# A change to a kernel

A Trainium2 kernel in raw Bass. Each change is traced through the code before it is run; then its result is given, and at the end why.

## The inputs

From the reference program:

~~~python
kernel_name = 'mk_seq_preln_d1_jaxref_r8_2e1bd5'
_drawn_inputs = setup_inputs
def setup_inputs(seed: int=0):
    np.random.seed(seed)
    _w = jnp.asarray
    def _L0_attn_setup():
        import math
        import jax, jax.numpy as jnp
        import numpy as np
        H = 16
        EPS = 1e-06
        def _rmsnorm(x, w):
            xf = x.astype(jnp.float32)
            y = xf * jax.lax.rsqrt(jnp.mean(xf * xf, axis=-1, keepdims=True) + EPS)
            return (y * w).astype(x.dtype)
        key = jax.random.key(seed)
        ks = jax.random.split(key, 4)
        B, S, D = (4, 192, 256)
        return {'x': jax.random.normal(ks[0], (B, S, D), jnp.float32), 'w_qkv': jax.random.normal(ks[1], (D, 3 * D), jnp.float32) * (1.0 / math.sqrt(D)), 'b_qkv': jnp.zeros((3 * D,), jnp.float32), 'q_ln_w': jnp.ones((D,), jnp.float32), 'k_ln_w': jnp.ones((D,), jnp.float32), 'w_out': jax.random.normal(ks[2], (D, D), jnp.float32) * (1.0 / math.sqrt(D)), 'b_out': jnp.zeros((D,), jnp.float32)}
    _L0_attn_in = _L0_attn_setup()
    def _L0_ffn_setup():
        import jax, jax.numpy as jnp
        import numpy as np
        HIDDEN = 256
        INTER = 688
        LUT_SIZE = 16
        def _ghost_linear(x, idx, lut):
            w = lut[idx]
            return jnp.einsum('bsh,oh->bso', x, w)
        key = jax.random.key(seed)
        k_x, k_lut, k_g, k_u, k_d = jax.random.split(key, 5)
        x = jax.random.normal(k_x, (2, 512, HIDDEN), dtype=jnp.float32)
        lut = jax.random.normal(k_lut, (LUT_SIZE,), dtype=jnp.float32) * 0.02
        gate_idx = jax.random.randint(k_g, (INTER, HIDDEN), 0, LUT_SIZE, dtype=jnp.int32)
        up_idx = jax.random.randint(k_u, (INTER, HIDDEN), 0, LUT_SIZE, dtype=jnp.int32)
        down_idx = jax.random.randint(k_d, (HIDDEN, INTER), 0, LUT_SIZE, dtype=jnp.int32)
        return {'x': x, 'lut': lut, 'gate_idx': gate_idx, 'up_idx': up_idx, 'down_idx': down_idx}
    _L0_ffn_in = _L0_ffn_setup()
    _d = {'L0_attn_x': _L0_attn_in['x'], 'L0_attn_w_qkv': _L0_attn_in['w_qkv'], 'L0_attn_b_qkv': _L0_attn_in['b_qkv'], 'L0_attn_q_ln_w': _L0_attn_in['q_ln_w'], 'L0_attn_k_ln_w': _L0_attn_in['k_ln_w'], 'L0_attn_w_out': _L0_attn_in['w_out'], 'L0_attn_b_out': _L0_attn_in['b_out'], 'L0_ffn_lut': _L0_ffn_in['lut'], 'L0_ffn_gate_idx': _L0_ffn_in['gate_idx'], 'L0_ffn_up_idx': _L0_ffn_in['up_idx'], 'L0_ffn_down_idx': _L0_ffn_in['down_idx']}
    _x0 = _d['L0_attn_x']
    _d['L0_attn_x'] = jax.random.normal(jax.random.fold_in(jax.random.key(seed), 1), (4, 1024, 256), dtype=_x0.dtype)
    del _x0
    return _d
def setup_inputs(seed=0):
    import zlib
    import numpy as np
    out = dict(_drawn_inputs(seed))
    spreads = {'L0_attn_b_qkv': (0.0, 0.1),
     'L0_attn_q_ln_w': (1.0, 0.6),
     'L0_attn_k_ln_w': (1.0, 0.587),
     'L0_attn_b_out': (0.0, 0.1)}
    factors = {}
    for name, (base, spread) in spreads.items():
        noise = np.random.default_rng([zlib.crc32(name.encode()), seed]).standard_normal(out[name].shape)
        drawn = base * np.exp(spread * noise) if base else spread * noise
        out[name] = jnp.asarray(drawn.astype(out[name].dtype))
    for name, factor in factors.items():
        out[name] = (out[name] * factor).astype(out[name].dtype)
    return out
~~~

## The kernel

This version passes the check below. Parts that the changes do not touch are left out, as marked.

~~~python
import struct
from contextlib import ExitStack
import concourse.bass as bass
from concourse import mybir
F32 = mybir.dt.float32
F32R = mybir.dt.float32r
BF16 = mybir.dt.bfloat16
I32 = mybir.dt.int32
ALU = mybir.AluOpType
ACT = mybir.ActivationFunctionType
AX_X = mybir.AxisListType.X
P = 128
# ... lines 13 to 16 left out
class Tally:
    def __init__(self, eng):
        self.eng, self.seen = eng, {}
    def __call__(self, sem, by=1):
        name = sem.name
        self.seen[name] = (sem, self.seen.get(name, (sem, 0))[1] + by)
        return self.seen[name][1]
    def count(self, sem):
        return self.seen.get(sem.name, (sem, 0))[1]
    def settle(self):
        self.eng.drain()
        for sem, n in self.seen.values():
            self.eng.sem_inc(sem, -n)
        self.seen = {}
def layer_kernel(nc, x, w_qkv, b_qkv, q_ln_w, k_ln_w, w_out, b_out, lut, gate_idx, up_idx, down_idx, out):
    B, S, D = x.shape
# ... lines 33 to 36 left out
    KD = D // P
    RT = S // P
    GH = 4
    NG = H // GH
    QC = 256
# ... lines 42 to 45 left out
    KROWS = NTERM * HD
    SROWS = KROWS + 3
    OC = (INTER + P - 1) // P
    OCP = OC * P
    LAST = INTER - (OC - 1) * P
# ... lines 51 to 54 left out
    assert S == 4 * D and NCH % (B - 1) == 0 and RT == 8 and KD == 2 and D == 256
    CH = 512
    NCHUNK = B * S // CH
    TC = CH // P
    UNITS = [(qc, kt) for qc in range(NQC) for kt in range(2 * qc + 2)]
    NU = len(UNITS)
    CHUNK_END = {UNITS.index((qc, 2 * qc + 1)): qc for qc in range(NQC)}
# ... lines 62 to 79 left out
    FILL_LEAD = 6
    def fill_unit(group, f):
        return NU * (group - 1) - FILL_LEAD + f * NU // NF
    def fills_of(u, nxt):
        groups = range(1, NG + 2 if nxt else NG)
# ... lines 85 to 105 stand in the diff
        for g in range(NG):
            for l, qc in CHUNK_END.items():
                u = NU * g + l + (4 if qc == NQC - 2 else 3)
                if u < NG * NU:
                    jobs[u].append(("C", g, qc))
# ... lines 111 to 120 stand in the diff
            jobs[g0 + u].append(job)
# ... lines 122 to 135 stand in the diff
                  for carry, nxt in ((False, True), (True, True), (True, False))}
    with ExitStack() as ctx:
        def sb(name, shape, dt=F32):
# ... lines 139 to 144 left out
        wqkv = sb("wqkv", [P, KD, 3 * D])
        wout = sb("wout", [P, KD, D])
        lnw = sb("lnw", [P, 2 * D])
        bias = sb("bias", [3, 4 * D], BF16)
        ones3 = sb("ones3", [3, P], BF16)
        lut_sb = sb("lut_sb", [P, NLUT])
        xin = sb("xin", [P, RT, D])
        xn = sb("xn", [P, 2, D])
        xnT = sb("xnT", [P, KD, S])
        stats = sb("stats", [P, RT, 6])
        mv = sb("mv", [P, RT, 2])
        var = sb("var", [P, RT])
        rstd = sb("rstd", [P, RT])
        minus_half = sb("minus_half", [P, RT])
        ss = sb("ss", [P, 2, 2])
# ... lines 160 to 163 left out
        mdiag = sb("mdiag", [P, GH * RT])
        mfull = sb("mfull", [P, GH * RT])
        mrow = sb("mrow", [P, GH * RT])
        mrest = sb("mrest", [P, 2, GH * RT])
        mcut = sb("mcut", [P, 3, GH * RT], BF16)
# ... lines 169 to 171 left out
        attn = sb("attn", [P, RT, D])
# ... lines 173 to 178 left out
        with ExitStack() as attention:
            def sba(name, shape, dt=F32):
                return attention.enter_context(nc.sbuf_tensor(name, shape, dt))
            sqj = sba("sqj", [P, 2, D], BF16)
            qkraw = sba("qkraw", [P, 2, 2 * D])
# ... lines 184 to 197 left out
        sc = ctx.enter_context(nc.psum_tensor("sc", [P, 2, GH, QC], F32))
        mx = ctx.enter_context(nc.psum_tensor("mx", [P, 2, BANK], F32))
        ov = ctx.enter_context(nc.psum_tensor("ov", [P, BANK], F32))
# ... lines 201 to 204 left out
        class Banks:
            def __init__(self):
                self.turn, self.turns = 0, None
            def of(self, *use):
                if self.turns is None:
                    k = self.turn % len(PROLOGUE)
                    self.turn += 1
                    return k, PROLOGUE[k]
                k = self.turns[use]
                return k, RING[k]
        bias_in, consts_in, weights_in, x_in = sem("bias_in"), sem("consts_in"), sem("weights_in"), sem("x_in")
# ... lines 216 to 221 left out
        bank_free = [sem(f"bank_free{i}") for i in range(4)]
        misc_act, misc_dve = sem("misc_act"), sem("misc_dve")
        var_ready, rstd_ready = sem("var_ready"), sem("rstd_ready")
        ss_ready, rs_ready, qkn_ready = sem("ss_ready"), sem("rs_ready"), sem("qkn_ready")
# ... lines 226 to 252 left out
        x2f = xin[:, :, :].rearrange("p (c t) d -> p c t d", c=2)
# ... lines 254 to 264 left out
        YB = [mx[:, 0, :], mx[:, 1, :]]
        TB = [ov[:, :], ms[:, :]]
        block = ctx.enter_context(nc.Block())
        @block.sync
        def _(sp):
# ... lines 270 to 272 left out
            sp.dma_start(xin[:, :, :], x_rows[0]).then_inc(x_in, 16)
            sp.dma_start(wqkv[:, :, :], w_qkv.rearrange("(k p) n -> p k n", p=P)).then_inc(weights_in, 16)
            sp.wait_ge(bias_cut_ready, 1)
            for i in range(3):
                sp.dma_start(bias[i:i + 1, :], bias_cut[i:i + 1, i, :]).then_inc(bias_placed, 16)
# ... lines 278 to 309 left out
            def body(b, carry, nxt):
                if nxt:
                    sp.wait_ge(xin_used, n(xin_used))
                    sp.dma_start(xin[:, :, :], x_rows[b + 1]).then_inc(x_in, 16)
# ... lines 314 to 350 left out
            for c in range(2):
                sp.wait_ge(f_x2_used, n(f_x2_used))
                sp.dma_start(x2f[:, c], x2_dram[c * CH:(c + 1) * CH, :].rearrange("(t p) d -> p t d", p=P)
                             ).then_inc(f_x2_in[c], 16)
            n.settle()
            def ffn_pair(i, more):
                for c in range(2):
                    r0 = (2 * i + c) * CH
                    for t in range(TC):
                        sp.wait_ge(f_out_ready, n(f_out_ready))
                        sp.dma_start(out_flat[bass.ds(r0 + t * P, P), :], yt[:, t % 2, :]).then_inc(f_stored[t % 2], 16)
                    if more:
                        sp.wait_ge(f_x2_used, n(f_x2_used))
                        sp.dma_start(x2f[:, c], x2_dram[bass.ds(r0 + 2 * CH, CH), :].rearrange("(t p) d -> p t d", p=P)
# ... lines 365 to 370 left out
        def _(pool):
# ... lines 372 to 384 left out
            pool.drain().then_inc(made, 1)
            def last_part(t):
                pool.wait_ge(p2_ready, n(p2_ready))
                r = rest[:, t % 2, :].rearrange("p (a r) -> p a r", a=4)
                cols = slice(t * P, (t + 1) * P)
                nc.gpsimd.tensor_tensor(parts[:, 2, :, cols], r, parts[:, 1, :, cols],
                                        ALU.subtract).then_inc(rest_free, 1)
                if t % (RT // 2) == RT // 2 - 1:
                    pool.drain().then_inc(parts_ready, 1)
            def roots_of_rows(m):
                pool.wait_ge(var_ready, n(var_ready))
                nc.gpsimd.tensor_tensor(rstd[:, 0:m], var[:, 0:m], minus_half[:, 0:m], ALU.pow).then_inc(rstd_ready, 1)
            def roots_of_qk(t):
                pool.wait_ge(ss_ready, n(ss_ready))
                nc.gpsimd.tensor_scalar(sse[:, t % 2, :], ss[:, t % 2, :], D * 1e-6, None, ALU.add).then_inc(pool_self, 1)
                pool.wait_ge(pool_self, n(pool_self))
                nc.gpsimd.tensor_tensor(rs[:, t % 2, :], sse[:, t % 2, :], minus_half[:, 0:2],
# ... lines 402 to 412 stand in the diff
            nc.gpsimd.memset(wlook[:, :], 0.0)
            n.settle()
            def body(b, carry, nxt):
                jobs = place_jobs(carry, nxt)
                step = 0
                for u in range(NG * NU):
                    l = u % NU
                    if is_diag(l):
                        pool.wait_ge(exp_diag, n(exp_diag))
# ... lines 422 to 433 stand in the diff
                        pool.wait_ge(picked_ready, n(picked_ready))
                        w = wlook[:, bass.ds((b * LUTB + i) * BANK, BANK)]
                        nc.gpsimd.tensor_tensor(w, w, picked[:, step % 2, :], ALU.add).then_inc(picked_free, 1)
                        step += 1
# ... lines 438 to 442 left out
            pool.drain().then_inc(lut_done, 1)
            roots_of_rows(TC)
            n.settle()
            with pool.Fori(0, NCHUNK // 2 - 1) as i:
                roots_of_rows(TC)
                roots_of_rows(TC)
                n.settle()
            roots_of_rows(TC)
# ... lines 451 to 458 stand in the diff
                nc.scalar.copy(xnT[:, :, t * P:(t + 1) * P],
                               m[:, 0:D].rearrange("p (k r) -> p k r", k=KD)).then_inc(bank_free[k], 1)
            def v_part(t):
                act.wait_ge(misc_act, n(misc_act))
# ... lines 463 to 476 stand in the diff
                nc.scalar.copy(parts[:, 0, :, t * P:(t + 1) * P],
                               m.rearrange("p (a r) -> p a r", a=4)).then_inc(p1_ready, 1)
            def second_part(t):
                act.wait_ge(r1_ready, n(r1_ready))
                nc.scalar.copy(parts[:, 1, :, t * P:(t + 1) * P],
                               rest[:, t % 2, :].rearrange("p (a r) -> p a r", a=4)).then_inc(p2_ready, 1)
            banks = Banks()
            IDX = [(src, oc * P, min(P, INTER - oc * P), D) for src in (gate_idx, up_idx) for oc in range(OC)]
            IDX += [(down_idx, hb * P, P, INTER) for hb in range(KD)]
            def load_indices(m):
                src, r0, rows, wide = IDX[m]
                if m >= 2:
                    act.wait_ge(idx_used, n(idx_used))
                act.dma_start(idx_i[0:rows, m % 2, 0:wide], src[r0:r0 + rows, :]).then_inc(idx_in[m % 2], 16)
# ... lines 491 to 504 stand in the diff
            banks.turns = START_TURNS
            for t in range(EARLY_V):
                v_part(t)
            n.settle()
            def body(b, carry, nxt):
                jobs = place_jobs(carry, nxt)
                banks.turns = BODY_TURNS[carry, nxt]
                def out_chunk(u):
                    act.wait_ge(av_done, u + 1)
                    c = u // NU * NQC + CHUNK_END[u % NU]
                    nc.scalar.copy(oT[:, c % 2, :], ov[:, 0:QC]).then_inc(oT_ready, 1)
                def job_part(job):
                    kind = job[0]
                    if kind == "V":
# ... lines 519 to 526 stand in the diff
                        act.wait_ge(misc_act, n(misc_act))
                        k, m = banks.of(*job)
                        nc.scalar.copy(attnT[:, :, :, :].rearrange("p t k r -> p (t k r)"), m).then_inc(bank_free[k], 1)
                for u in range(NG * NU):
                    l = u % NU
                    if u >= 2:
                        if (l - 2) % NU in CHUNK_END:
# ... lines 534 to 541 left out
                    for job in jobs.get(u - 2, []):
                        if job[0] == "T":
                            second_part(job[1])
                    for job in jobs.get(u - 1, []):
                        job_part(job)
                for job in jobs[NG * NU - 1]:
                    job_part(job)
                out_chunk(NG * NU - 1)
                for job in [] if nxt else TAIL:
                    job_part(job)
# ... lines 552 to 556 left out
            def x_high(c, p):
                act.wait_ge(f_tr_ready, n(f_tr_ready))
                nc.scalar.copy(xTh[:, c, :, 2 * p * P:2 * (p + 1) * P].rearrange("p k (t r) -> p t k r", t=2),
# ... lines 560 to 562 left out
            nc.scalar.copy(whi[:, :], wlook[:, :]).then_inc(f_w_hi, 1)
# ... lines 564 to 578 left out
        def _(dve):
# ... lines 580 to 583 left out
            def signal(s):
                nc.vector.engine_nop().then_inc(s, 1)
            banks = Banks()
            nc.vector.memset(ones3[:, :], 1.0)
# ... lines 588 to 590 left out
            nc.vector.tensor_tensor(bias_rest[:, :], bias_row[:, :], bias_cut[:, 0, :], ALU.subtract)
            own()
            nc.vector.tensor_copy(bias_cut[:, 1, :], bias_rest[:, :])
# ... lines 594 to 612 stand in the diff
                dve.wait_ge(xn_free, n(xn_free))
                normed(xn[:, t % 2, :], xin[:, t, :], t).then_inc(xn_ready, 1)
                if t == RT - 1:
                    signal(xin_used)
            def qk_norm(t):
                dve.wait_ge(rs_ready, n(rs_ready))
                for i in range(2):
                    last = nc.vector.scalar_tensor_tensor(
                        out=qkn[:, i * D:(i + 1) * D], in0=qkraw[:, t % 2, i * D:(i + 1) * D],
                        scalar=rs[:, t % 2, i:i + 1], in1=lnw[:, i * D:(i + 1) * D], op0=ALU.mult, op1=ALU.mult)
                last.then_inc(qkn_ready, 1)
            def t_part(t):
                dve.wait_ge(rest_free, n(rest_free))
                dve.wait_ge(p1_ready, n(p1_ready))
                k, m = banks.of("T", t)
                nc.vector.tensor_tensor(rest[:, t % 2, :].rearrange("p (a r) -> p a r", a=4),
# ... lines 629 to 636 stand in the diff
                h, pieces = f // len(FILLS), FILLS[f % len(FILLS)]
                for qt, k0, w, col, diag in pieces:
                    src = m[:, col:col + w]
                    at = slice(h * RT + qt, h * RT + qt + 1)
                    if diag:
                        last = nc.vector.tensor_tensor_reduce(
                            out=maxj[:, k, col:col + w], in0=src, in1=causal[:, BANK - w:], scale=1.0, scalar=LEAST,
                            op0=ALU.add, op1=ALU.max, accum_out=mdiag[:, at])
                    else:
                        last = nc.vector.reduce_max(mfull[:, at], src, AX_X)
                last.then_inc(bank_free[k], 1)
# ... lines 648 to 661 left out
            def n_part(group):
                dve.wait_ge(misc_dve, n(misc_dve))
                k, m = banks.of("N", group)
                nc.vector.tensor_copy(mcutT[0:96, :], m[0:96, 0:P // 2].bitcast(BF16)).then_inc(bank_free[k], 1)
# ... lines 666 to 687 stand in the diff
                nc.vector.memset(ks[g][KROWS:SROWS, :, :].rearrange("p h s -> p (h s)").bitcast(F32), TWO_ONES)
            for c in [k * OCP for k in range(2 * KD)]:
                nc.vector.memset(idxT[:, c + INTER:c + OCP], -1.0)
            nc.vector.memset(idxT[:, DOWN0 + (OC - 1) * D:], -1.0)
            own()
            IDX = []
            for src_col in (0, UP0):
                for oc in range(OC):
                    rows = P if oc < OC - 1 else LAST
                    IDX.append((rows, [(src_col + k * OCP + oc * P, rows, P, k) for k in range(KD)]))
            for hb in range(KD):
                IDX.append((P, [(DOWN0 + oc * D + hb * P, P, P if oc < OC - 1 else LAST, oc) for oc in range(OC)]))
            seq = 0
            for m, (rows, blocks) in enumerate(IDX):
                wide = INTER if m >= 2 * OC else D
                dve.wait_ge(idx_in[m % 2], n(idx_in[m % 2], 16))
                nc.vector.tensor_copy(idx_bf[0:rows, 0:wide], idx_i[0:rows, m % 2, 0:wide]).then_inc(idx_cast, 1)
                if m + 2 < len(IDX):
                    signal(idx_used)
                for col, cols, prt, k in blocks:
                    seq += 1
                    dve.wait_ge(idx_bank, seq)
                    last = nc.vector.tensor_copy(idxT[0:prt, col:col + cols],
                                                 PROLOGUE[seq % 2][0:prt, 0:cols // 2].bitcast(BF16))
                    last.then_inc(idx_bank_free, 1)
            banks.turns = START_TURNS
# ... lines 714 to 723 left out
            def body(b, carry, nxt):
                jobs = place_jobs(carry, nxt)
                banks.turns = BODY_TURNS[carry, nxt]
                step = 0
                def job_part(job):
# ... lines 729 to 734 stand in the diff
                        g, qc = job[1:3]
                        dve.wait_ge(misc_dve, n(misc_dve))
                        k, m = banks.of(*job)
                        o = m[:, 0:2 * P].rearrange("p (t h c) -> p t h c", t=2, h=GH)
                        nc.vector.reciprocal(rden[:, qc % 2, :, :], o[:, :, :, HD])
                        own()
                        nc.vector.tensor_tensor(
                            attn[:, 2 * qc:2 * qc + 2, g * GH * HD:(g + 1) * GH * HD].rearrange("p t (h c) -> p t h c", h=GH),
                            o[:, :, :, 0:HD], rden[:, qc % 2, :, :].unsqueeze(3).broadcast_to([P, 2, GH, HD]),
                            ALU.mult).then_inc(bank_free[k], 1)
                    elif kind == "OP":
                        t = job[1]
                        dve.wait_ge(x2_stored[t % 2], n(x2_stored[t % 2], 16))
                        dve.wait_ge(xres_in[t % 2], n(xres_in[t % 2], 16))
                        dve.wait_ge(misc_dve, n(misc_dve))
                        k, m = banks.of(*job)
                        nc.vector.tensor_tensor(x2t[:, t % 2, :], m[:, 0:D], xres[:, t % 2, :],
                                                ALU.add).then_inc(bank_free[k], 1)
                        signal(x2_ready)
                for u in range(NG * NU):
# ... lines 755 to 769 stand in the diff
                    if nxt and l in LUT_UNITS:
                        i, j = step % LUTB, step // LUTB
                        dve.wait_ge(picked_free, n(picked_free))
                        nc.vector.tensor_scalar(picked[:, step % 2, :], idxT[:, bass.ds((b * LUTB + i) * BANK, BANK)],
                                                float(j), lut_sb[:, j:j + 1], ALU.is_equal,
                                                ALU.mult).then_inc(picked_ready, 1)
                        step += 1
                for job in jobs[NG * NU - 1] + ([] if nxt else TAIL):
                    job_part(job)
# ... lines 779 to 785 left out
            dve.wait_ge(lut_done, 1)
            signal(stacks_read)
            signal(f_x2_used)
# ... lines 789 to 795 stand in the diff
                    normed(xnf[:, t, :], x2f[:, c, t, :], t).then_inc(f_xn_ready, 1)
            def x_low(c, p):
                dve.wait_ge(f_xhi_ready, n(f_xhi_ready))
# ... lines 799 to 812 left out
            def ffn_pair(more):
                for c in range(2):
# ... lines 815 to 829 left out
                    for t in range(TC):
                        dve.wait_ge(f_stored[t % 2], n(f_stored[t % 2], 16))
                        dve.wait_ge(f_y_ready, n(f_y_ready))
                        nc.vector.tensor_tensor(yt[:, t % 2, :], YB[t % 2][:, 0:D], x2f[:, c, t, :],
                                                ALU.add).then_inc(f_y_free, 1)
                        signal(f_out_ready)
                    if more:
                        signal(f_x2_used)
# ... lines 838 to 844 left out
        def _(pe):
            n = Tally(pe)
            banks, reads = Banks(), {}
            def take(*use):
                k, m = banks.of(*use)
                pe.wait_ge(bank_free[k], n(bank_free[k]))
                reads[use] = k, n.count(bank_free[k]) + 1
                return m
            def evacuated(*use):
                k, count = reads[use]
                pe.wait_ge(bank_free[k], count)
            def transpose_rows(t):
                m = take("X", t)
                pe.wait_ge(xn_ready, n(xn_ready))
# ... lines 859 to 878 stand in the diff
                for a in range(4):
                    last = nc.tensor.transpose(m[:, a * P:(a + 1) * P], qkn[:, a * P:(a + 1) * P], ident[:, :])
                last.then_inc(misc_act, 1)
            def fill(group, f):
                m = take("fill", group, f)
                g = group % NG
                h, pieces = f // len(FILLS), FILLS[f % len(FILLS)]
                for qt, k0, w, col, _ in pieces:
                    last = nc.tensor.matmul(m[:, col:col + w], qs[g][0:KROWS, h, qt * P:(qt + 1) * P],
                                            ks[g][0:KROWS, h, k0:k0 + w], start=True, stop=True)
                last.then_inc(fill_ready, 1)
            def transpose_maxima(group):
                m = take("N", group)
# ... lines 892 to 894 left out
            def scores(g, l, u):
# ... lines 896 to 900 left out
                for h in range(GH):
                    last = nc.tensor.matmul(sc[:, u % 2, h, 0:w], ks[g][0:SROWS, h, kt * P:(kt + 1) * P],
                                            qs[g][0:SROWS, h, q0:q0 + w], start=True, stop=True)
                last.then_inc(sc_ready, 1)
            for k in range(4):
                pe.sem_inc(bank_free[k], 1)
# ... lines 907 to 916 stand in the diff
                pe.wait_ge(idx_cast, m + 1)
                blocks = KD if m < 2 * OC else OC
                rows = LAST if m < 2 * OC and m % OC == OC - 1 else P
                for kb in range(blocks):
# ... lines 921 to 924 left out
                    nc.tensor.transpose(PROLOGUE[seq % 2][0:cols, 0:rows // 2].bitcast(BF16),
                                        idx_bf[0:rows, kb * P:kb * P + cols], identb[0:rows, 0:rows]).then_inc(idx_bank, 1)
            pe.wait_ge(idx_bank_free, seq)
            pe.wait_ge(stack_ready[0], n(stack_ready[0], 2 * NTERM * 16))
            banks.turns = START_TURNS
            for f in range(NF):
# ... lines 931 to 937 stand in the diff
            evacuated("V", EARLY_V - 1)
            scores(0, 0, 0)
            scores(0, 1, 1)
            n.settle()
            def body(b, carry, nxt):
# ... lines 943 to 956 stand in the diff
                        transpose_qk(job[1])
                    elif kind == "N":
                        transpose_maxima(job[1])
                    elif kind == "C":
                        g, qc = job[1:3]
                        m = take(*job)
                        if (g, qc) == (NG - 1, NQC - 1):
                            pe.wait_ge(oT_ready, n(oT_ready))
                        for i in range(2):
                            last = nc.tensor.transpose(m[:, i * P:(i + 1) * P],
                                                       oT[:, (g * NQC + qc) % 2, i * P:(i + 1) * P], ident[:, :])
                        last.then_inc(misc_dve, 1)
                    elif kind == "OT":
                        evacuated("C", NG - 1, *job[1:])
                        m = take(*job)
                        for i in range(2):
                            for k in range(KD):
                                last = nc.tensor.transpose(m[:, (i * KD + k) * P:(i * KD + k + 1) * P],
                                                           attn[:, 2 * job[1] + i, k * P:(k + 1) * P], ident[:, :])
                        last.then_inc(misc_act, 1)
                    elif kind == "OP":
                        evacuated("OT", job[1] // 2, *job[2:])
                        m = take(*job)
                        nc.tensor.matmul(m[:, 0:D], ones3[:, :], bias[:, 3 * D:], start=True, stop=False)
                        for k in range(KD):
                            last = nc.tensor.matmul(m[:, 0:D], attnT[:, job[1] % 2, k, :], wout[:, k, :],
                                                    start=False, stop=k == KD - 1)
                        last.then_inc(misc_dve, 1)
                for u in range(total):
                    g, l = divmod(u, NU)
                    fills = fills_of(u, nxt)
                    def some_fills(k):
                        for _ in range(min(k, len(fills))):
                            group, f = fills.pop(0)
# ... lines 991 to 993 left out
                    some_fills(1)
# ... lines 995 to 997 left out
                    if u + 2 < total:
                        scores((u + 2) // NU, (u + 2) % NU, u + 2)
# ... lines 1000 to 1006 stand in the diff
                    if is_diag(l):
                        pe.wait_ge(masked, n(masked))
                    qc, kt = UNITS[l]
# ... lines 1010 to 1012 left out
                    for h in range(GH):
                        last = nc.tensor.matmul(ov[32 * h:32 * (h + 1), QC - w:QC],
                                                vaug[:, kt, g * GH + h, :], probs[:, u % 2, h, 0:w],
                                                start=kt == 0, stop=kt == 2 * qc + 1)
                        if h == 0 and l == NU - 3:
                            last.then_inc(stack_free, 1)
                    last.then_inc(av_done, 1)
                    some_fills(len(fills))
                for job in [] if nxt else TAIL:
                    job_part(job)
                if nxt:
                    evacuated("V", EARLY_V - 1)
# ... lines 1025 to 1029 left out
            for k in range(NRING):
                pe.wait_ge(bank_free[k], 1)
            def transpose_pair(c, p):
                for i in range(2):
                    t = 2 * p + i
                    pe.wait_ge(f_xn_ready, n(f_xn_ready))
                    for k in range(KD):
                        last = nc.tensor.transpose(TB[p][:, (i * KD + k) * P:(i * KD + k + 1) * P],
                                                   xnf[:, t, k * P:(k + 1) * P], ident[:, :])
                last.then_inc(f_tr_ready, 1)
# ... lines 1040 to 1048 left out
            def ffn_pair(more):
                for c in range(2):
                    ahead = more or c == 0
                    for oc in range(OC):
                        pe.wait_ge(f_gu_free, n(f_gu_free))
                        for col0, dst in ((0, GB[oc % 2]), (UP0, UB[oc % 2])):
                            terms = [(k, wh, xh) for k in range(KD) for wh, xh in ((1, 1), (0, 1), (1, 0))]
                            for i, (k, wh, xh) in enumerate(terms):
                                last = nc.tensor.matmul(dst, weight(col0 + k * OCP + oc * P, P, wh), (xTh if xh else xTl)[:, c, k, :],
                                                        start=i == 0, stop=i == len(terms) - 1)
                        last.then_inc(f_gu_ready, 1)
                        if ahead and oc in (1, 3):
                            transpose_pair(1 - c, oc // 2)
                    for p in range(TC // 2):
                        for pieces in (range(OC - 1), range(OC - 1, OC)):
                            for i in range(2):
# ... lines 1065 to 1067 left out
                                for oc in pieces:
                                    if t == 0:
                                        pe.wait_ge(f_h_ready, n(f_h_ready))
                                    for j, (hh, wh) in enumerate(((1, 1), (0, 1), (1, 0))):
                                        last = nc.tensor.matmul(YB[i][:, 0:D], (hhi if hh else hlo)[:, oc, t * P:(t + 1) * P],
                                                                weight(DOWN0 + oc * D, D, wh), start=oc == 0 and j == 0,
                                                                stop=oc == OC - 1 and j == 2)
                                if OC - 1 in pieces:
                                    last.then_inc(f_y_ready, 1)
# ... lines 1077 to 1084 left out
def kernel(**inputs):
# ... lines 1086 to 1091 left out
    for name in _INS:
        a = _np.ascontiguousarray(inputs[name])
        arrays[f"in_{name}_dram"] = a
        args.append(nc.dram_tensor(f"in_{name}_dram", a.shape, _mybir.dt.from_np(a.dtype), kind="ExternalInput").ap())
    shape = inputs['L0_attn_x'].shape
    args.append(nc.dram_tensor("out_0_dram", shape, _mybir.dt.float32, kind="ExternalOutput").ap())
# ... lines 1098 to 1100 left out
~~~

## The check

Each version is built for the chip and then run in the instruction-level simulator with its race detector on. The run must end, and the outputs must be finite and agree with the reference within bounds. A version can fail by a data race, a semaphore race, a deadlock, NaN or inf, wrong values, a read of memory that it has not written, or a refusal by the build. The simulator fills memory that was never written with NaN and refuses most reads of bytes that still belong to an earlier tile. The race detector takes semaphore waits and drains, with what follows from them, as order. Queue order serves between TensorE's matmuls and transposes, except in the row-tile case below; on another engine it does not order a compute instruction's write after an earlier compute instruction's read, whatever the distance. It also counts as data races, when nothing orders them, two engines on one PSUM bank and 32-partition quadrant, reads included; two matmuls from different row tiles of one tiling mode into one bank and quadrant; and two Pool instructions in which different Q7 cores both read or both write the same 16 partitions, the cores being counted from each operand's start partition. A wait on an engine's compute instruction covers its earlier compute instructions. Most reads of SBUF or PSUM bytes last written under another tensor's name are refused, padding included.

## Change 1, to the kernel above

~~~diff
--- before.py
+++ after.py
@@ -85,21 +85,19 @@
         return [(g, f) for g in groups for f in range(NF) if fill_unit(g, f) == u]
     EARLY = [f for f in range(NF) if fill_unit(1, f) < 0]
     CUT_UNIT = NU - FILL_LEAD - 1
-    ORDER = []
-    for t in range(RT + 1):
-        if t < RT:
-            ORDER += [("X", t), ("QK", t)]
-        if t:
-            ORDER.append(("T", t - 1))
-    STATS_UNIT = 4
+    STEPS = []
+    for t in range(RT):
+        STEPS.append([("X", t)] + ([("T", t - 2)] if t >= 2 else []))
+        STEPS.append([("Q", t)])
+        STEPS.append([("K", t)] + ([("R", t - 1)] if t >= 1 else []))
+    STEPS += [[("T", RT - 2)], [("R", RT - 1)], [], [("T", RT - 1)]]
+    STATS_UNITS = [2, 3, 4, 5]
     EARLY_V = 2
     LUT_UNITS = [l for l in range(NU) if not is_diag((l + 1) % NU)]
     assert len(LUT_UNITS) * NG == NLUT * LUTB
     TAIL = [("C", NG - 1, NQC - 1), ("OT", 3), ("OP", 6), ("OP", 7)]
     def place_jobs(carry, nxt):
         jobs = {u: [] for u in range(NG * NU)}
-        for t, u in zip(range(EARLY_V, RT), [1, 3, 6, 9, 11, 13], strict=True):
-            jobs[u].append(("V", t))
         if carry:
             for u, job in zip([0, 2, 5, 7], TAIL, strict=True):
                 jobs[u].append(job + ("before",))
@@ -111,10 +109,12 @@
             if g < NG - 1 or nxt:
                 jobs[NU * g + CUT_UNIT + 1].append(("N", (g + 1) % NG))
         if nxt:
-            free = [u for u in range(STATS_UNIT + 4, 3 * NU - FILL_LEAD - 8) if not jobs[u]]
-            for u, job in zip(free, ORDER, strict=False):
-                jobs[u].append(job)
-            assert len(free) >= len(ORDER)
+            free = [u for u in range(STATS_UNITS[-1] + 4, 3 * NU - FILL_LEAD - 7) if not jobs[u]]
+            for u, step in zip(free, STEPS, strict=False):
+                jobs[u] += step
+            assert len(free) >= len(STEPS)
+        for t, u in zip(range(EARLY_V, RT), [1, 3, 6, 8, 14, 15], strict=True):
+            jobs[u].append(("V", t))
         g0 = (NG - 1) * NU
         for u, job in [(5, ("OT", 0)), (6, ("OP", 0)), (7, ("OP", 1)), (9, ("OT", 1)), (10, ("OP", 2)),
                        (11, ("OP", 3)), (16, ("OT", 2)), (17, ("OP", 4)), (18, ("OP", 5))]:
@@ -122,14 +122,13 @@
         if nxt:
             jobs[g0 + 13].append(("V", 0))
             jobs[g0 + 19].append(("V", 1))
-        assert all(len(j) == 1 for j in jobs.values() if j)
         return jobs
     NRING = 3
     def turns(uses):
         return {use: i % NRING for i, use in enumerate(uses)}
     def unit_uses(u, carry, nxt):
         fills = [("fill", g, f) for g, f in fills_of(u, nxt)]
-        return fills[:1] + place_jobs(carry, nxt)[u] + fills[1:]
+        return fills[:1] + [job for job in place_jobs(carry, nxt)[u] if job[0] != "R"] + fills[1:]
     START_TURNS = turns([("fill", 0, f) for f in range(NF)] + [("N", 0)] + [("V", t) for t in range(EARLY_V)]
                         + [("fill", 1, f) for f in EARLY])
     BODY_TURNS = {(carry, nxt): turns([use for u in range(NG * NU) for use in unit_uses(u, carry, nxt)] + TAIL)
@@ -402,11 +401,12 @@
                                         ALU.pow).then_inc(rs_ready, 1)
             pool.sem_inc(pool_self, -3)
             roots_of_rows(RT)
-            for kind, t in ORDER:
-                if kind == "QK":
-                    roots_of_qk(t)
-                elif kind == "T":
-                    last_part(t)
+            for step in STEPS:
+                for kind, t in step:
+                    if kind == "K":
+                        roots_of_qk(t)
+                    elif kind == "T":
+                        last_part(t)
             nc.gpsimd.memset(vaug[:, :, :, :].rearrange("p t h c -> p (t h c)"), 0.0).then_inc(pool_self, 1)
             pool.wait_ge(pool_self, n(pool_self))
             nc.gpsimd.memset(vaug[:, :, :, HD:HD + 1], 1.0).then_inc(vaug_made, 1)
@@ -422,12 +422,13 @@
                         p = probs[:, u % 2, :, 0:P]
                         nc.gpsimd.affine_select(out=p, in_=p, compare_op=ALU.is_ge, fill=0.0, base=0,
                                                 pattern=[[0, GH], [1, P]], channel_multiplier=-1).then_inc(masked, 1)
-                    for job in jobs[u - 1] if u else []:
+                    for job in jobs.get(u - 2, []):
                         if job[0] == "T":
                             last_part(job[1])
-                        elif job[0] == "QK":
+                    for job in jobs.get(u - 1, []):
+                        if job[0] == "K":
                             roots_of_qk(job[1])
-                    if nxt and u == STATS_UNIT + 1:
+                    if nxt and u == STATS_UNITS[-1] + 1:
                         roots_of_rows(RT)
                     if nxt and l in LUT_UNITS:
                         i = step % LUTB
@@ -451,8 +452,6 @@
         @block.scalar
         def _(act):
             n = Tally(act)
-            def signal(s):
-                act.drain().then_inc(s, 1)
             def x_part(t):
                 act.wait_ge(misc_act, n(misc_act))
                 k, m = banks.of("X", t)
@@ -463,14 +462,13 @@
                 k, m = banks.of("V", t)
                 nc.scalar.copy(vaug[:, t, :, 0:HD],
                                m[:, 0:D].rearrange("p (h c) -> p h c", h=H)).then_inc(bank_free[k], 1)
-            def qk_part(t):
+            def qk_part(i, t):
                 act.wait_ge(misc_act, n(misc_act))
-                k, m = banks.of("QK", t)
-                nc.scalar.copy(qkraw[:, t % 2, :], m)
-                nc.scalar.activation(sqj[:, 0, :], m[:, 0:D], ACT.Square, accum_out=ss[:, t % 2, 0:1])
-                nc.scalar.activation(sqj[:, 1, :], m[:, D:], ACT.Square,
-                                     accum_out=ss[:, t % 2, 1:2]).then_inc(ss_ready, 1)
-                signal(bank_free[k])
+                k, m = banks.of("QK"[i], t)
+                last = nc.scalar.activation(sqj[:, i, :], m[:, 0:D], ACT.Square, accum_out=ss[:, t % 2, i:i + 1])
+                if i == 1:
+                    last.then_inc(ss_ready, 1)
+                nc.scalar.copy(qkraw[:, t % 2, i * D:(i + 1) * D], m[:, 0:D]).then_inc(bank_free[k], 1)
             def t_part(t):
                 act.wait_ge(misc_act, n(misc_act))
                 k, m = banks.of("T", t)
@@ -491,14 +489,18 @@
             load_indices(0)
             load_indices(1)
             act.wait_ge(made, 1)
-            for kind, t in ORDER:
-                if kind == "X":
-                    x_part(t)
-                elif kind == "QK":
-                    qk_part(t)
-                else:
-                    t_part(t)
-                    second_part(t)
+            for i, step in enumerate(STEPS):
+                for kind, t in step:
+                    if kind == "X":
+                        x_part(t)
+                    elif kind in "QK":
+                        qk_part("QK".index(kind), t)
+                    elif kind == "T":
+                        t_part(t)
+                for kind, t in STEPS[i - 1] if i else []:
+                    if kind == "T":
+                        second_part(t)
+            second_part(RT - 1)
             for m in range(2, len(IDX)):
                 load_indices(m)
             act.wait_ge(vaug_made, 1)
@@ -519,8 +521,8 @@
                         v_part(job[1])
                     elif kind == "X":
                         x_part(job[1])
-                    elif kind == "QK":
-                        qk_part(job[1])
+                    elif kind in "QK":
+                        qk_part("QK".index(kind), job[1])
                     elif kind == "T":
                         t_part(job[1])
                     elif kind == "OT":
@@ -594,19 +596,21 @@
             own()
             nc.vector.tensor_tensor(bias_cut[:, 2, :], bias_rest[:, :], bias_cut[:, 1, :],
                                     ALU.subtract).then_inc(bias_cut_ready, 1)
-            def row_stats(rows):
-                for t, row in enumerate(rows):
-                    nc.vector.bn_stats(stats[:, t, :], row)
+            def rows_var(m):
                 own()
-                for t in range(len(rows)):
+                for t in range(m):
                     nc.vector.bn_aggr(mv[:, t, :], stats[:, t, :])
                 own()
-                nc.vector.tensor_scalar(var[:, 0:len(rows)], mv[:, 0:len(rows), 1], 1e-5, None, ALU.add).then_inc(var_ready, 1)
+                nc.vector.tensor_scalar(var[:, 0:m], mv[:, 0:m, 1], 1e-5, None, ALU.add).then_inc(var_ready, 1)
             def normed(to, row, t):
                 return nc.vector.tensor_scalar(to, row, mv[:, t, 0:1], rstd[:, t:t + 1], ALU.subtract, ALU.mult)
-            def batch_stats():
-                dve.wait_ge(x_in, n(x_in, 16))
-                row_stats([xin[:, t, :] for t in range(RT)])
+            def batch_stats(i):
+                if i == 0:
+                    dve.wait_ge(x_in, n(x_in, 16))
+                for t in (2 * i, 2 * i + 1):
+                    nc.vector.bn_stats(stats[:, t, :], xin[:, t, :])
+                if i == RT // 2 - 1:
+                    rows_var(RT)
             def norm_tile(t):
                 if t == 0:
                     dve.wait_ge(rstd_ready, n(rstd_ready))
@@ -629,8 +633,6 @@
                                         m.rearrange("p (a r) -> p a r", a=4),
                                         parts[:, 0, :, t * P:(t + 1) * P], ALU.subtract).then_inc(bank_free[k], 1)
                 signal(r1_ready)
-                if t + 1 < RT:
-                    qk_norm(t + 1)
             def fill_part(group, f):
                 k, m = banks.of("fill", group, f)
                 dve.wait_ge(fill_ready, n(fill_ready))
@@ -666,22 +668,24 @@
                 signal(mcutT_ready)
             dve.sem_inc(xn_free, 2)
             dve.sem_inc(rest_free, 2)
-            batch_stats()
+            for i in range(RT // 2):
+                batch_stats(i)
             norm_tile(0)
             norm_tile(1)
             dve.wait_ge(consts_in, 16 * 3)
             nc.vector.tensor_scalar(lnw[:, 0:D], lnw[:, 0:D], float(D ** 0.5) / float(HD ** 0.5), None, ALU.mult)
             nc.vector.tensor_scalar(lnw[:, D:], lnw[:, D:], float(D ** 0.5), None, ALU.mult)
             own()
-            for kind, t in ORDER:
-                if kind == "X" and 0 < t < RT - 1:
-                    norm_tile(t + 1)
-                if (kind, t) == ("QK", 0):
-                    qk_norm(0)
-                if kind == "T":
-                    t_part(t)
-                else:
-                    banks.of(kind, t)
+            for step in STEPS:
+                for kind, t in step:
+                    if kind == "X" and 0 < t < RT - 1:
+                        norm_tile(t + 1)
+                    if kind == "R":
+                        qk_norm(t)
+                    elif kind == "T":
+                        t_part(t)
+                    else:
+                        banks.of(kind, t)
             n.settle()
             nc.vector.memset(mfull[:, :], LEAST)
             for g in range(NG):
@@ -729,6 +733,8 @@
                     kind = job[0]
                     if kind == "T":
                         t_part(job[1])
+                    elif kind == "R":
+                        qk_norm(job[1])
                     elif kind == "N":
                         n_part(job[1])
                     elif kind == "C":
@@ -755,15 +761,12 @@
                     g, l = divmod(u, NU)
                     for job in jobs[u - 1] if u else []:
                         job_part(job)
-                    for job in jobs[u - 2] if u >= 2 else []:
-                        if job == ("QK", 0):
-                            qk_norm(0)
                     for group, f in fills_of(u, nxt):
                         fill_part(group, f)
                     if l == CUT_UNIT and (nxt or g < NG - 1):
                         cut_maxima()
-                    if nxt and u == STATS_UNIT:
-                        batch_stats()
+                    if nxt and u in STATS_UNITS:
+                        batch_stats(STATS_UNITS.index(u))
                     for job in jobs.get(u + 1, []):
                         if job[0] == "X":
                             norm_tile(job[1])
@@ -789,7 +792,9 @@
             signal(f_x2_used)
             def chunk_stats(c):
                 dve.wait_ge(f_x2_in[c], n(f_x2_in[c], 16))
-                row_stats([x2f[:, c, t, :] for t in range(TC)])
+                for t in range(TC):
+                    nc.vector.bn_stats(stats[:, t, :], x2f[:, c, t, :])
+                rows_var(TC)
             def norm_rows(c):
                 dve.wait_ge(rstd_ready, n(rstd_ready))
                 for t in range(TC):
@@ -859,20 +864,19 @@
                 for h in range(KD):
                     last = nc.tensor.transpose(m[:, h * P:(h + 1) * P], xn[:, t % 2, h * P:(h + 1) * P], ident[:, :])
                 last.then_inc(misc_act, 1)
-            def project(t, c0, c1, between=lambda k: None):
-                m = take("QK" if c0 == 0 else "V", t)
-                w = c1 - c0
-                nc.tensor.matmul(m[:, 0:w], ones3[:, :], bias[:, c0:c1], start=True, stop=False)
+            def project(kind, t):
+                m = take(kind, t)
+                c0 = "QKV".index(kind) * D
+                nc.tensor.matmul(m[:, 0:D], ones3[:, :], bias[:, c0:c0 + D], start=True, stop=False)
                 for h in range(KD):
-                    last = nc.tensor.matmul(m[:, 0:w], xnT[:, h, t * P:(t + 1) * P], wqkv[:, h, c0:c1],
+                    last = nc.tensor.matmul(m[:, 0:D], xnT[:, h, t * P:(t + 1) * P], wqkv[:, h, c0:c0 + D],
                                             start=False, stop=h == KD - 1)
-                    if h == 0 and c0 == 0:
+                    if kind == "Q" and h == 0:
                         last.then_inc(xn_free, 1)
-                        between(1)
                 last.then_inc(misc_act, 1)
-            def qk(t, between=lambda k: None):
+            def queries(t):
                 evacuated("X", t)
-                project(t, 0, 2 * D, between)
+                project("Q", t)
             def transpose_qk(t):
                 m = take("T", t)
                 pe.wait_ge(qkn_ready, n(qkn_ready))
@@ -907,10 +911,18 @@
             pe.wait_ge(made, 1)
             pe.wait_ge(weights_in, 16 * 2)
             pe.wait_ge(bias_placed, 48)
-            for kind, t in ORDER:
-                {"X": transpose_rows, "QK": qk, "T": transpose_qk}[kind](t)
-            for t in (RT - 2, RT - 1):
-                evacuated("T", t)
+            for step in STEPS:
+                for kind, t in step:
+                    if kind == "X":
+                        transpose_rows(t)
+                    elif kind == "Q":
+                        queries(t)
+                    elif kind == "K":
+                        project("K", t)
+                    elif kind == "T":
+                        transpose_qk(t)
+            for job in (("Q", RT - 1), ("K", RT - 1), ("T", RT - 2), ("T", RT - 1)):
+                evacuated(*job)
             n.settle()
             seq = 0
             for m in range(2 * OC + KD):
@@ -931,7 +943,7 @@
                 fill(0, f)
             transpose_maxima(0)
             for t in range(EARLY_V):
-                project(t, 2 * D, 3 * D)
+                project("V", t)
             pe.wait_ge(stack_ready[1], n(stack_ready[1], 2 * NTERM * 16))
             for f in EARLY:
                 fill(1, f)
@@ -943,14 +955,16 @@
                 jobs = place_jobs(carry, nxt)
                 banks.turns = BODY_TURNS[carry, nxt]
                 total = NG * NU
-                def job_part(job, between=lambda k: None):
+                def job_part(job):
                     kind = job[0]
                     if kind == "V":
-                        project(job[1], 2 * D, 3 * D)
+                        project("V", job[1])
                     elif kind == "X":
                         transpose_rows(job[1])
-                    elif kind == "QK":
-                        qk(job[1], between)
+                    elif kind == "Q":
+                        queries(job[1])
+                    elif kind == "K":
+                        project("K", job[1])
                     elif kind == "T":
                         if job[1] == 0:
                             pe.wait_ge(stack_ready[NG - 1], n(stack_ready[NG - 1], 2 * NTERM * 16))
@@ -1000,7 +1014,7 @@
                     elif nxt:
                         scores(0, (u + 2) % NU, u + 2)
                     for job in jobs[u]:
-                        job_part(job, some_fills)
+                        job_part(job)
                     some_fills(1)
                     if g == 0 and is_diag(l) and UNITS[l][1] >= EARLY_V:
                         evacuated("V", UNITS[l][1])
~~~

### Trace

1. The diff in order.
   - Constants: ORDER (X, QK, T) becomes STEPS (X, Q, K, R, T, several per step). STATS_UNIT 4 becomes units 2 to 5.
   - place_jobs: steps fill free units, V moves to 1, 3, 6, 8, 14, 15, and the one-job assert goes. R takes no turn in the ring.
   - Pool: last_part runs at u-2 and the roots on K at u-1.
   - ACT: `signal` is removed. qk_part is split by half, with the Square before the copy into qkraw. second_part comes a step later.
   - DVE: the stats are split (`stats`, `mv`, `var`), and qk_norm leaves t_part to become R.
   - PE: project by kind, 256 columns per bank. Evacuation at the prologue's end is widened.

2. Do the slots suffice? Units 9 to 46 are 38. C and N hold 14, 15, 22, 24, 28, 34, 35, 42, 44, leaving 29. STEPS has 8·3 + 4 = 28 entries, so the assert holds. The last, T7, lands on unit 45. Pool and ACT finish its parts at 47, and fills of the next batch's group 0 start at 4·20 − 20 − 6 = 54.

3. Do the new V slots come in time, and is xnT intact? Tiles 2 to 7 are needed at diagonal units 4, 5, 10, 11, 18, 19, and their projections are at 1, 3, 6, 8, 14, 15. X(0) overwrites only tile 0 at unit 9. X(6) is step 18, well past unit 15, and x_part waits on misc_act from a later PE instruction. Closed.

4. Ring bookkeeping: PE in a unit does one fill, then the jobs in list order, then the other fills. `fills[:1] + [job ... != "R"] + fills[1:]` matches that. A unit with X and T increments misc_act twice, and ACT serves the same list in the same order. R matches no printed branch of PE's or ACT's chain, since `"R" in "QK"` is false. In the prologue X, Q, K and T take one bank each on PE, ACT and DVE, 32 uses in all. With four prologue banks, as `bank_free` suggests (PROLOGUE itself is in left-out lines), the last four uses are Q7, K7, T6, T7, exactly the four evacuated before `n.settle()`.

5. Stats: batch_stats(0) waits on x_in, and each call does two bn_stats. Call 3, at unit 5, runs rows_var, whose first own() separates bn_stats from bn_aggr. `mv` was last read by norm_tile before that own(). `var` is rewritten only after Pool's earlier read returned through rstd_ready. Pool's roots run at unit 6, and norm_tile(0) at unit 8 waits on rstd_ready. The body of own() is in left-out lines, but its role is the same as in the unchanged cuts of bias.

6. qkn is a single buffer. Does R(t+1) overwrite it while PE still transposes tile t? T(t) is in step 3t+6 and R(t+1) in step 3t+8. DVE's t_part(t) waits on p1_ready, which ACT gives after misc_act from T(t). For the end, T6 is step 24 and R7 step 25. Closed for every t.

7. qkraw, ss and rs have two slots. Does Q(t+2) on ACT overwrite slot t before DVE's R(t) has read it? R(t) is step 3t+5, T(t) is 3t+6, Q(t+2) is 3t+7. PE's T(t) waits on qkn_ready, and ACT's Q(t+2) waits on misc_act from a later PE matmul. The write is ordered after the read.

8. Now the opposite direction: does R(t) read qkraw only after ACT wrote it? The writer is now:
   `last = nc.scalar.activation(sqj[:, i, :], ..., accum_out=ss[...])`
   `if i == 1: last.then_inc(ss_ready, 1)`
   `nc.scalar.copy(qkraw[:, t % 2, i * D:(i + 1) * D], m[:, 0:D]).then_inc(bank_free[k], 1)`
   The reader is qk_norm: `dve.wait_ge(rs_ready, n(rs_ready))`, then `in0=qkraw[:, t % 2, i * D:(i + 1) * D]`. rs_ready comes from Pool, which waits on ss_ready. Formerly the copy stood ahead of both Squares, so ss_ready covered it. Now the K copy follows the increment, and its only signal is bank_free[k], which PE waits on. The Q copy precedes K's Square and stays covered. So columns 256 to 511 of slot t%2 need some other order.

9. Middle trip, t = 3: K(3) is step 11, then step 12 holds X(4) and T(2), and R(3) is in step 14. DVE's t_part(2) waits on p1_ready, given by ACT's copy for T(2), which stands after K(3)'s copy in ACT's queue. The Trainium skill states that ScalarE's queue is strict FIFO, and the check lets a wait on a compute instruction cover the engine's earlier compute instructions. Ordered. Last trip, t = 7: T6, step 24, lies between K7 (23) and R7 (25). Ordered. In general T(t−1) serves R(t) for t ≥ 1.

10. First trip, t = 0: no T(−1) exists. The prologue steps are [X0], [Q0], [K0], [X1], [Q1], [K1, R0], [X2, T0]. DVE between its start and R(0) does:
   - batch_stats, norm_tile(0) and norm_tile(1), with waits on x_in, rstd_ready and xn_free 1 and 2 (seeded by its own sem_inc);
   - consts_in and the lnw scaling;
   - `banks.of` for X0, Q0, K0, which waits on nothing;
   - at X1, norm_tile(2), waiting for xn_free 3, which is Q(0)'s h == 0 matmul;
   - `banks.of` for Q1 and K1, then qk_norm(0), waiting for rs_ready 1.

11. Does either of the last two waits imply K(0)'s copy? xn_free 3 comes from PE inside Q(0), before K(0) is projected, so it covers ACT only through x_part(0). rs_ready 1 comes from Pool's roots_of_qk(0), whose waits are ss_ready 1 and pool_self; ss_ready 1 is met by K(0)'s Square. The copy is the next ACT instruction. Being issued next does not make it complete: nothing DVE has waited for follows it. PE's take of that bank, or ACT's x_part(1), would follow it, but no wait of DVE before R(0) depends on them.

12. So `qkraw[:, 0, 256:512]` is written by ACT and read by DVE without order in the prologue, on every schedule. In time the two Pool operations probably let the copy finish first, so values would likely be right; the detector goes by waits and drains, though. The old `signal(bank_free[k])` drain fed only PE and would not have closed this either.

13. Remaining places: matmul outputs of 256 fp32 columns stay inside one bank; Q and K bias slices 0:256 and 256:512 have width 256; second_part moved one step later still precedes reuse of rest[t%2], since rest_free returns through Pool after p2_ready. No deadlock shows: T(t) on PE needs R(t), whose inputs were issued earlier.

14. Weighing: schedule, ring, qkn and WAR on qkraw close. The read of K's half of qkraw by qk_norm(0) stays open and is met early in the prologue. The forecast is a data race in SBUF between ACT's copy and DVE's scalar_tensor_tensor.

Verdict before the run: it fails with a data race (chance of passing: 5 in 100).

### Result

The version failed with a data race.

~~~text
RaceCondition: Single-core race (core 0)
READ(qkraw) without proper synchronization with prior op WRITE(qkraw) which is Activation instruction #7, but this READ is only synchronized with Activation instructions through #6.
Prior Instruction I-1220 : ACT TensorCopy out=[dt.float32@qkraw_set+256:[[1024, 128], [1, 256]]] in=[dt.float32@sc_set+512:[[2048, 128], [1, 256]]]  update:S[bank_free2]++1
Current Instruction I-2567 : DVE TensorScalarPtr out=[dt.float32@qkn_set+256:[[512, 128], [1, 256]]] in=[dt.float32@qkraw_set+256:[[1024, 128], [1, 256]], dt.float32@rs_set+1:[[4, 128], [1, 1]], dt.float32@lnw_set+256:[[512, 128], [1, 256]]] op0=AluOpType.mult reverse0=False op1=AluOpType.mult reverse1=False apply_transpose=False is_tensor_scalar_addr=False is_scalar_tensor_tensor=True is_tensor_tensor_scan=False negate_second_output=False  update:S[qkn_ready]++1
~~~

## Trying a fix

Steps 8 to 12 found this fault. I-1220 is ACT's copy of K(0) into `qkraw` at offset 256, signalling only bank_free2; I-2567 is `qk_norm(0)` reading it, with Activation covered through #6 while the copy is #7. `ss_ready` must cover that copy; a drain after it does so for every tile.

~~~diff
--- before.py
+++ after.py
@@ -466,8 +466,8 @@
                 act.wait_ge(misc_act, n(misc_act))
                 k, m = banks.of("QK"[i], t)
-                last = nc.scalar.activation(sqj[:, i, :], m[:, 0:D], ACT.Square, accum_out=ss[:, t % 2, i:i + 1])
+                nc.scalar.activation(sqj[:, i, :], m[:, 0:D], ACT.Square, accum_out=ss[:, t % 2, i:i + 1])
+                nc.scalar.copy(qkraw[:, t % 2, i * D:(i + 1) * D], m[:, 0:D]).then_inc(bank_free[k], 1)
                 if i == 1:
-                    last.then_inc(ss_ready, 1)
-                nc.scalar.copy(qkraw[:, t % 2, i * D:(i + 1) * D], m[:, 0:D]).then_inc(bank_free[k], 1)
+                    act.drain().then_inc(ss_ready, 1)
             def t_part(t):
                 act.wait_ge(misc_act, n(misc_act))
~~~

The drain stands after K's copy, so `ss_ready`, then Pool's `rs_ready`, now carries both copies and both Squares to `qk_norm`. Each tile still gives one `ss_ready` and one `bank_free` per bank, so no count moves, and the drain waits only for ACT's own work, so no cycle forms. The drain also separates successive tiles' writes to `sqj`. The remaining risk is a second fault that the early stop hid, in the new body schedule or left-out lines. Chance of passing: 82 in 100.

The patched version passed the check.

The pass confirms the cause, tied to step 10's first trip. The patched version was not run on a chip. The patch cures the fault: `act.drain().then_inc(ss_ready, 1)` stands behind both K instructions, so `qk_norm` now waits for the copy. It gives up the change's drain-free `qk_part`, and Pool's roots can no longer start before K's copy ends. By step 9 the tiles after the first had an order already.

## Why change 1 failed

The check's rule decides: a wait on a compute instruction's increment covers that instruction and the engine's earlier compute instructions, never a later one.

The Trainium skill's architecture overview calls unsynchronized concurrent access to one memory a real hazard. In the failing version nothing traced in the code orders this pair on a chip. Harm there was not run and stays unclear.

The trace in hindsight. The forecast was right, by the true cause. Steps 8 to 11 decided it and hold: the K copy follows the `ss_ready` increment, T(t−1) orders R(t) only from t = 1, and none of DVE's waits before R(0) covers K(0)'s copy.

The patched version keeps the slots and the qkn order of steps 2 to 7, and its pass shows no fault there. Step 4 rested on the left-out PROLOGUE and step 5 on the left-out body of own(). Step 10's list passes over the bias cuts at DVE's start and does not say that lines there are left out; the message, which shows the read ordered with ACT only through #6, settles that no wait among them covers the copy. Step 12's view that values would likely be right is a guess, not run.

To carry over. When a change moves a write behind the instruction that carries the increment its reader depends on, follow the reader's wait back to that exact instruction and ask what else covers the write, testing the first trip apart from the later ones.
